# A change to a kernel

A Trainium2 kernel in raw Bass. Each change is traced through the code before it is run; then its result is given, and at the end why.

## The inputs

From the reference program:

~~~python
kernel_name = 'mk_conv_attn_hybrid_d2_conv_nchw384_r2_262ab9'
~~~

The reference program's inputs, by name, type and shape:

~~~text
x: float32 [32, 192, 32, 32]
L0_conv_w_qkv: float32 [576, 192]
L0_conv_b_qkv: float32 [576]
L0_conv_temperature: float32 [8, 1, 1]
L0_conv_w_proj: float32 [192, 192]
L0_conv_b_proj: float32 [192]
L1_attn_Wq: float32 [192, 192]
L1_attn_Wk: float32 [192, 192]
L1_attn_Wv: float32 [192, 192]
L1_ffn_W1: float32 [768, 192]
L1_ffn_b1: float32 [768]
L1_ffn_W2: float32 [192, 768]
L1_ffn_b2: float32 [192]
~~~

## The kernel

This version passes the check below. Parts that the changes do not touch are left out, as marked.

~~~python
from contextlib import ExitStack
import numpy as np
import concourse.bass as bass
from concourse import mybir
F32 = mybir.dt.float32
F16 = mybir.dt.float16
BF16 = mybir.dt.bfloat16
ALU = mybir.AluOpType
ACT = mybir.ActivationFunctionType
AX = mybir.AxisListType
RMAX = bass.bass_isa.ReduceOp.max
RADD = bass.bass_isa.ReduceOp.add
P = 128
C = 192
CH = C // 2
NTOK = 1024
TT = NTOK // P
XH = 8
XD = C // XH
NH = 6
D = C // NH
HID = 4 * C
MH = HID // P
NGROUPS = 5
LN_EPS = 1e-5
Q_EPS = 1e-5
QB = 128.0
NORM_EPS2 = 1e-24
MASKED = -1e30
WTOP = 16.0
UNITS = NH * TT
KI = UNITS // 3
GROUP = 6
TILES = [(1, 7), (3, 5), (0, 6), (2, 4)]
AHEAD = 3
PV_AT = (8, 11)
BATCH = 4
NBI = KI // BATCH
SUMS = 4
MAXES = 16
OT_AT, BACK_AT = 18, 19
RING = 4
STACKS = 8 * 16
def qtile(n):
    return TILES[n // 6 % 4][n % 2]
def triple_of(n):
    return 2 * (n // 6) + n % 2
def unit_of(k, hh):
    return 6 * (k // 2) + k % 2 + 2 * hh
def last_slot(images):
    return 12 * (NBI * images - 1) + BACK_AT
def triples_at(images, slot):
    return [k for k in range(KI * images) if 6 * (k // 2) + PV_AT[k % 2] == slot]
def batches_at(images, slot, at):
    return [j for j in range(NBI * images) if 12 * j + at == slot]
def batch_tiles(j):
    return sorted(qtile(unit_of(k, 0)) for k in range(BATCH * j, BATCH * j + BATCH))
def place(k):
    return batch_tiles(k // BATCH).index(qtile(unit_of(k, 0)))
def sum_col(n):
    k = triple_of(n)
    return 3 * (BATCH * (k // BATCH % SUMS) + place(k)) + n % 6 // 2
def transposed(images):
    out = []
    for slot in range(last_slot(images) + 1):
        m = slot - AHEAD
        if 0 <= m < UNITS * images:
            out += [(slot, "p", m, c0, min(4, qtile(m) + 1 - c0)) for c0 in range(0, qtile(m) + 1, 4)]
        out += [(slot, "o", j, 0, 0) for j in batches_at(images, slot, BACK_AT)]
    return out
CHUNKS = {images: transposed(images) for images in (2, GROUP)}
PT_IMG = len(CHUNKS[2]) // 4
assert all(len(c) == 2 * PT_IMG * images for images, c in CHUNKS.items())
STEPS = ["xt0", "xt1", "xt2", "xt3", "g0", "g1", "wg0", "wg1", "na", "rb", "u", "mt", "t0", "t1", "t2", "t3",
         "z0", "z1", "z2", "z3", "qk0", "qk1", "qk2", "qk3", "qk4", "qk5", "v0", "v1", "v2", "v3"]
FREES = {"wg0": 2, "wg1": 2, "mt": 2}
LN_PER = 26
XSOFT = 9
FRONT_STEPS = len(STEPS)
NEEDS = {"g0": "xt3", "wg0": "g1", "na": "wg1", "mt": "u", "t0": "mt", "qk0": "z3"}
def bank_of(step):
    return STEPS.index(step) % 2
def freed(step):
    i = STEPS.index(step)
    return sum(FREES.get(s, 1) for s in STEPS[i % 2:i + 1:2])
FRONT_FREES = [freed(STEPS[-2]), freed(STEPS[-1])]
assert FRONT_STEPS % 2 == 0
SLOTS = {"xt0": 0, "xt1": 1, "xt2": 2, "xt3": 4, "g0a": 5, "g0": 6, "g1a": 7, "g1": 8, "wg0": 9, "wg1": 10,
# ... lines 89 to 91 left out
SMALL_SLOTS = {"norms": 12, "rdiag": 13, "logits": 16, "xexp": 17, "attn": 17.5, "ln_stats0": 22, "ln_stats1": 25,
               "ln_norm0": 27, "ln_norm1": 28, "ln_round0": 28.5, "ln_round1": 29}
def hybrid_kernel(nc, x, wa, wb, wv, wpt, bp, temp, w3, w1, b1, w2, b2, out):
    B = x.shape[0]
    GS = B // NGROUPS
    assert GS == GROUP and B - NGROUPS * GS == 2
    ctx = ExitStack()
    with ctx:
        def sb(name, shape, dt=F32):
            return ctx.enter_context(nc.sbuf_tensor(name, shape, dt))
        def sem(name):
            return ctx.enter_context(nc.semaphore(name))
        ident = sb("ident", [P, P])
        ident16 = sb("ident16", [P, P], F16)
# ... lines 106 to 110 left out
        WT = sb("WT", [CH + 1, 2, 2 * C])
        WV = sb("WV", [CH, 2, C + 1])
        WPT = sb("WPT", [CH, 2, C])
        IADD = sb("IADD", [CH + 1, 2, C])
# ... lines 115 to 124 left out
        mrs = sb("mrs", [P, TT])
        negone = sb("negone", [P, TT])
        sc = sb("sc", [P, 64])
        X = sb("X", [CH + 1, 2, NTOK])
        XT = sb("XT", [P, TT, C + 1])
        Z = XT[:, :, 0:C]
        zt = sb("zt", [P, 3, NTOK], F16)
        small = zt[:, :, :].rearrange("p a b -> p (a b)").bitcast(F32)
        G = small[0:CH + 1, 0:2 * (C + 1)].rearrange("p (a b) -> p a b", a=2)
        TK = small[0:CH + 1, 386:386 + 2 * C].rearrange("p (a b) -> p a b", a=2)
        U = small[0:CH, 770:770 + 2 * C].rearrange("p (a b) -> p a b", a=2)
        LOG = small[0:CH, 1154:1154 + 2 * CH].rearrange("p (a b) -> p a b", a=2)
        NK = sb("NK", [CH, 4])
        RD = sb("RD", [CH, 2, CH])
        ATT = RD
        MT = sb("MT", [CH + 1, 2, C])
        hi_z = sb("hi_z", [P, 3 * NTOK], F16)
        QKH = hi_z[:, :].rearrange("p (a b) -> p a b", a=3)
        zcat = hi_z[:, :].rearrange("p (a b) -> p a b", a=TT)
        PROD = hi_z[0:CH + 1, :].bitcast(F32)[:, 0:4 * C].rearrange("p (a b) -> p a b", a=2)
        T0 = sb("T0", [P, 2, TT, C])
        QS0 = sb("QS0", [P, NH, NTOK], F16)
        KS0 = sb("KS0", [P, NH, NTOK], F16)
        V0 = sb("V0", [P, TT, C])
        odd = sb("odd", [P, GS * 3 * NTOK if GS * 3 * NTOK > 18432 else 18432], F16)
        QS1 = odd[:, 0:6144].rearrange("p (a b) -> p a b", a=NH)
        KS1 = odd[:, 6144:12288].rearrange("p (a b) -> p a b", a=NH)
        QKL = odd[:, 12288:15360].rearrange("p (a b) -> p a b", a=3)
        V1 = odd[:, 15360:18432].bitcast(F32).rearrange("p (a b) -> p a b", a=TT)
        QS, KS, V = [QS0, QS1], [KS0, KS1], [V0, V1]
        Z2 = odd[:, 0:GS * 3 * NTOK].rearrange("p (b h j n) -> p b h j n", b=GS, h=2, j=3)
        Y2 = odd[:, 0:GS * 3 * NTOK].bitcast(F32).rearrange("p (b h n) -> p b h n", b=GS, h=2)
        T1 = sb("T1", [P, GS, TT, C])
        BF = T1[:, GS - 1, 0:4, :].rearrange("p t c -> p (t c)")
        T1H = T1[:, :, :, :].rearrange("p b (h t) c -> p b h (t c)", h=2)
        work = sb("work", [P, 9216])
        PS = [work[:, 0:1024].rearrange("p (a b) -> p a b", a=2), work[:, 1024:3072].rearrange("p (a b) -> p a b", a=2)]
        PTS = [work[:, 3072:5120].rearrange("p (a b) -> p a b", a=RING),
               work[:, 5120:9216].rearrange("p (a b) -> p a b", a=RING)]
        H = work[:, 0:512 * MH].rearrange("p (m n) -> p m n", m=MH)
        HS = work[:, 512 * MH:512 * 3 * MH].bitcast(F16).rearrange("p (h s m n) -> p h s m n", h=2, s=2, m=MH)
        OS = work[0:CH, 0:4096].rearrange("p (s c n) -> p s c n", s=4, c=2)
        OT = work[:, 4096:4096 + 4 * 4 * C].rearrange("p (s n) -> p s n", s=4)
# ... lines 168 to 170 left out
        stats = sb("stats", [P, TT, 6])
        mv = sb("mv", [P, TT, 2])
        rstd = sb("rstd", [P, TT])
# ... lines 174 to 193 left out
        S = ctx.enter_context(nc.psum_tensor("S", [P, 2, 1024], F32))
        PT = [ctx.enter_context(nc.psum_tensor(f"PT{i}", [P, 512], F32)) for i in range(2)]
        OUT = ctx.enter_context(nc.psum_tensor("OUT", [P, 512], F32))
        FR = ctx.enter_context(nc.psum_tensor("FR", [P, 512], F32))
        FB = [FR[:, :], S[:, 0, 512:1024]]
        Y = [S[:, i // 2, 512 * (i % 2):512 * (i % 2) + 512] for i in range(4)]
        ZP = [FR[:, :], OUT[:, :]]
# ... lines 201 to 218 left out
        stacked = [sem(f"stacked{i}") for i in range(2)]
        scores_full = sem("scores_full")
        max_made = sem("max_made")
        exp_made = sem("exp_made")
# ... lines 223 to 225 left out
        oT_made = sem("oT_made")
        t1_step = sem("t1_step")
        ln2_step = sem("ln2_step")
        rstd2_made = sem("rstd2_made")
        z2lo_made = sem("z2lo_made")
        z2t_full = sem("z2t_full")
        z2t_made = sem("z2t_made")
        y1_full = sem("y1_full")
        z2_normed = sem("z2_normed")
        z2_rounded = sem("z2_rounded")
# ... lines 236 to 254 left out
        def groups(e, body, tail):
            with e.Fori(0, NGROUPS) as g:
                body(g)
                tail(g)
        LAST = NGROUPS
        def after(g, u, per, n):
            return g * (GS * per) + (u * per + n)
        def wait_freed(e, g, u, step, less=0):
            b = bank_of(step)
            e.wait_ge(front_free[b], after(g, u, FRONT_FREES[b], freed(step) - less))
        def fronts_at(slot, run, parts, fronts):
            for u in range(fronts):
                for name, at in parts:
                    if UNITS * u + int(at) == slot:
                        run(name, u)
        def by_act(i, chunk):
            return chunk[1] == "p" and chunk[3] > 0
        def pt_copy(eng, copy, g, images, i):
            _, _, m, c0, k = CHUNKS[images][i]
            eng.wait_ge(pt_full[i % 2], after(g, 0, PT_IMG, i // 2 + 1))
            if m >= 2 * RING:
                eng.wait_ge(pv_made, after(g, 0, KI, triple_of(m - 2 * RING) + 1))
            copy(PTS[m % 2][:, m // 2 % RING, P * c0:P * (c0 + k)], PT[i % 2][:, 0:P * k]).then_inc(pt_free[i % 2], 1)
        def chunks_at(images, slot):
            return [(i, c) for i, c in enumerate(CHUNKS[images]) if c[0] == slot]
        def alone(e):
            e.sem_inc(passed, 1)
        block = ctx.enter_context(nc.Block())
        @block.sync
        def _(sp):
# ... lines 285 to 290 left out
            def load_x(b):
                sp.dma_start(X[0:CH, :, :], x[b].rearrange("(c p) n -> p c n", p=CH)).then_inc(x_in, 16)
            def front(g, u, more):
                if more:
                    sp.wait_ge(front_full, after(g, u, FRONT_STEPS, STEPS.index("t3") + 1))
                    load_x(g * GS + (u + 1))
                sp.wait_ge(qklo_made, after(g, u, 6, 6))
                for grp in range(2):
                    for r, stack, srcs in ((grp, QS, (QKH, QKL, QKH, QKL)), (2 + grp, KS, (QKH, QKH, QKL, QKL))):
                        for part in range(4):
                            sp.dma_start(stack[u % 2][32 * part:32 * part + 32, 3 * grp:3 * grp + 3, :],
                                         srcs[part][32 * r:32 * r + 32, :, :]).then_inc(stacked[grp], 16)
            def store(b, s, n):
                hf = s % 2
                sp.wait_ge(os_made, n)
                sp.dma_start(out[b].rearrange("(c p) n -> p c n", p=CH)[:, :, 512 * hf:512 * hf + 512],
                             OS[:, s, :, :]).then_inc(stored[s], 16)
# ... lines 308 to 314 left out
            def body(g):
                for u in range(GS):
                    front(g, u + 1, True)
            def group_tail(g):
                with sp.Fori(0, GS // 2) as b2:
                    for s in range(4):
                        store(g * GS + b2 * 2 + s // 2, s, g * (2 * GS) + b2 * 4 + (s + 3))
# ... lines 322 to 328 left out
        def _(pool):
# ... lines 330 to 350 left out
            pool.affine_select(out=bm, in_=bm, compare_op=ALU.is_ge, fill=MASKED, base=XD - 1,
                               pattern=[[0, 2], [XD, CH // XD], [0, XD]], channel_multiplier=-1).then_inc(cst_made, 1)
            pool.tensor_copy(ident16[:, :], ident[:, :]).then_inc(cst_made, 1)
            pool.tensor_copy(identb[:, :], ident[:, :]).then_inc(cst_made, 1)
            pool.wait_ge(prep, 3)
# ... lines 356 to 360 left out
            def front(g, u):
                pool.wait_ge(norm2_made, after(g, u, 1, 1))
                pool.tensor_tensor(NK[:, :], NK[:, :], halfneg[0:CH, 0:4], ALU.pow).then_inc(rnorm_made, 1)
                pool.wait_ge(ln_step, after(g, u, LN_PER, 16))
                pool.tensor_tensor(rstd[:, :], mv[:, :, 1], epst[:, :], ALU.add).then_inc(rstd_made, 1)
                pool.wait_ge(rstd_made, after(g, u, 2, 1))
                pool.tensor_tensor(rstd[:, :], rstd[:, :], halfneg[:, 0:TT], ALU.pow).then_inc(rstd_made, 1)
                for hf in range(2):
                    pool.wait_ge(ln_step, after(g, u, LN_PER, 25 + hf))
                    ts = slice(4 * hf, 4 * hf + 4)
                    pool.tensor_tensor(zcat[:, ts, C:2 * C], Z[:, ts, :], zcat[:, ts, 0:C],
                                       ALU.subtract).then_inc(zlo_made, 1)
            front(0, 0)
            def body(g):
                for u in range(GS):
                    front(g, u + 1)
            def group_tail(g):
                with pool.Fori(0, GS) as b:
                    ab = pool.snap(g * GS + b)
                    pool.wait_ge(ln2_step, ab * 16 + 16)
                    pool.wait_ge(z2_normed, ab * 8 + 8)
                    pool.tensor_tensor(rstd[:, :], mv[:, :, 1], epst[:, :], ALU.add).then_inc(rstd2_made, 1)
                    pool.tensor_tensor(mrs[:, :], mv[:, :, 0], negone[:, :], ALU.mult).then_inc(rstd2_made, 1)
                    pool.wait_ge(rstd2_made, ab * 4 + 1)
                    pool.tensor_tensor(rstd[:, :], rstd[:, :], halfneg[:, 0:TT], ALU.pow).then_inc(rstd2_made, 1)
                    pool.wait_ge(rstd2_made, ab * 4 + 3)
                    pool.tensor_tensor(mrs[:, :], mrs[:, :], rstd[:, :], ALU.mult).then_inc(rstd2_made, 1)
                    for hf in range(2):
                        pool.wait_ge(z2_rounded, ab * 2 + (hf + 3))
                        ts = slice(4 * hf, 4 * hf + 4)
                        pool.tensor_tensor(zcat[:, ts, C:2 * C], Z[:, ts, :], zcat[:, ts, 0:C],
                                           ALU.subtract).then_inc(z2lo_made, 1)
                pool.wait_ge(max1_step, (g + 1) * (GS * MH + 1) + MH)
                alone(pool)
                pool.partition_all_reduce(gam1, run1, P, RMAX).then_inc(gam1_made, 1)
                pool.wait_ge(max2_step, (g + 1) * (GS * 2 + 1))
                alone(pool)
                pool.partition_all_reduce(gam2, run2, P, RMAX).then_inc(gam2_made, 1)
            groups(pool, body, group_tail)
            front(LAST, 1)
        @block.tensor
        def _(pe):
# ... lines 403 to 407 left out
            def front_part(name, g, u):
                FR = FB[bank_of({"g0a": "g0", "g1a": "g1"}.get(name, name))]
                if name not in ("g0", "g1"):
                    step = {"g0a": "g0", "g1a": "g1"}.get(name, name)
                    i = STEPS.index(step)
                    if i >= 2:
                        wait_freed(pe, g, u, STEPS[i - 2])
                    elif u:
                        wait_freed(pe, g, u - 1, STEPS[i - 2])
                    if step in NEEDS:
                        wait_freed(pe, g, u, NEEDS[step])
# ... lines 419 to 472 left out
                elif name.startswith("qk"):
                    i = int(name[2:])
                    m, hf = i // 2, i % 2
                    for j in range(3):
                        for w in (W3h, W3l):
                            last = mm(FR, w[:, j, P * m:P * m + P], zt[:, j, 512 * hf:512 * hf + 512],
                                      start=(j == 0 and w is W3h), stop=(j == 2 and w is W3l))
                else:
                    k = int(name[1:])
                    for t in range(2):
                        for j in range(3):
                            for w in (W3h, W3l):
                                last = mm(FR[:, C * t:C * t + C], zt[:, j, (2 * k + t) * P:(2 * k + t + 1) * P],
                                          w[:, j, 2 * C:3 * C], start=(j == 0 and w is W3h),
                                          stop=(j == 2 and w is W3l))
                last.then_inc(front_full, 1)
            def turn_z(bank, k):
                v = bank.bitcast(F16).rearrange("p (j n) -> p j n", j=4)
                for t in range(2):
                    for j in range(3):
                        last = tr(v[:, j, P * t:P * t + P], zcat[:, 2 * k + t, P * j:P * j + P], ident16[:, :])
                return last
            pe.sem_inc(ot_full, 4)
            pe.sem_inc(y2_full, 4)
            pe.sem_inc(z2t_full, 4)
            pe.sem_inc(z2lo_made, 2)
            for name in SLOTS:
                front_part(name, 0, 0)
            def attention(g, images, fronts):
                for n in range(last_slot(images) + 1):
                    if n < UNITS * images:
                        u, h, qt = n // UNITS, 3 * (n % UNITS // 24) + n % 6 // 2, qtile(n)
                        if n % 24 == 0:
                            pe.wait_ge(stacked[n % UNITS // 24], after(g, u, STACKS, STACKS))
                        if n >= 2:
                            pe.wait_ge(exp_made, after(g, 0, UNITS, n - 1))
                        q = QS[u % 2][:, h, P * qt:P * qt + P]
                        w = P * (qt + 1)
                        for c0 in range(0, w, 512):
                            mm(S[:, n % 2, c0:min(w, c0 + 512)], q, KS[u % 2][:, h, c0:min(w, c0 + 512)],
                               start=True, stop=c0 + 512 < w)
                        mm(S[:, n % 2, w - P:w], identb[:, :], causal[:, :], start=False,
                           stop=True).then_inc(scores_full, 1)
                    for i, (_, kind, m, c0, k) in chunks_at(images, n):
                        bank = PT[i % 2]
                        if kind == "p" and c0 == 0:
                            pe.wait_ge(exp_made, after(g, 0, UNITS, m + 1))
                        if kind == "p":
                            if i >= 2:
                                pe.wait_ge(pt_free[i % 2], after(g, 0, PT_IMG, i // 2))
                            for j in range(c0, c0 + k):
                                last = tr(bank[:, P * (j - c0):P * (j - c0) + P], PS[m % 2][:, m // 2 % 2, P * j:P * j + P],
                                          ident[:, :])
                            last.then_inc(pt_full[i % 2], 1)
                    for k in triples_at(images, n):
                        u, grp, qt = k // KI, k % KI // 8, qtile(unit_of(k, 0))
                        done = [i for i, c in enumerate(CHUNKS[images]) if c[1] == "p" and c[2] <= unit_of(k, 2)]
                        for b in range(2):
                            pe.wait_ge(pt_free[b], after(g, 0, PT_IMG, max(i for i in done if i % 2 == b) // 2 + 1))
                        if k % KI == 0:
                            for step in STEPS[-2:]:
                                wait_freed(pe, g, u, step)
                        if k and k % BATCH == 0:
                            pe.wait_ge(oT_made, after(g, 0, NBI, k // BATCH))
                        o = P * place(k)
                        for j in range(qt + 1):
                            for hh in range(3):
                                h = 3 * grp + hh
                                last = mm(OUT[32 * hh:32 * hh + 32, o:o + P],
                                          V[u % 2][:, j, D * h:D * h + D], PTS[k % 2][:, unit_of(k, hh) // 2 % RING, P * j:P * j + P],
                                          start=(j == 0), stop=(j == qt), tile_position=(0, 32 * hh))
                        last.then_inc(pv_made, 1)
                    for i, (_, kind, j, _, _) in chunks_at(images, n):
                        if kind == "o":
                            pe.wait_ge(pt_free[i % 2], after(g, 0, PT_IMG, i // 2))
                            pe.wait_ge(oT_made, after(g, 0, NBI, j + 1))
                            for q in range(BATCH):
                                last = tr(PT[i % 2][:, CH * q:CH * q + CH], oT[:, P * q:P * q + P],
                                          ident[0:CH, 0:CH])
                            last.then_inc(pt_full[i % 2], 1)
                    fronts_at(n, lambda name, u: front_part(name, g, u + 1), SLOTS.items(), fronts)
            def ffn1(rhs, bank, i):
                for j in range(3):
                    last = mm(bank, W1b[:, j, P * (i % 6):P * (i % 6) + P], rhs[:, j, :],
                              start=(j == 0), stop=(j == 2))
                return last
            def turn_out(src, hf):
                for c in range(2):
                    for t in range(4):
                        o = 512 * c + P * t
                        last = tr(S[0:CH, hf, o:o + P], src(t, c), ident[:, :])
                return last
            def body(g):
                attention(g, GS, GS)
            def group_tail(g):
                nb = g + 1
                pe.wait_ge(t1_step, nb * (GS * 3 * NBI))
                for i in range(2):
                    pe.wait_ge(front_free[i], nb * (GS * FRONT_FREES[i]) + FRONT_FREES[i])
                for st in stacked:
                    pe.wait_ge(st, nb * (GS * STACKS) + STACKS)
                alone(pe)
                def turn_z2(ab, k):
                    if k % 2 == 0:
                        pe.wait_ge(z2lo_made, ab * 2 + (k // 2 + 3))
                    if k >= 2:
                        pe.wait_ge(z2t_made, ab * 4 + (k - 1))
                    turn_z(ZP[k % 2], k).then_inc(z2t_full, 1)
                def y1(b, ab, ab1):
                    for m in range(MH):
                        if m == 0:
                            pe.wait_ge(z2t_made, ab * 4 + 4)
                            alone(pe)
                        pe.wait_ge(max1_step, ab * MH + g + (m + MH - 1))
                        alone(pe)
                        for hf in range(2):
                            bank = S[:, m % 2, 512 * hf:512 * hf + 512]
                            mm(bank, B1S[:, P * m:P * m + P], onesb[:, :].broadcast_to([P, 512]), start=True, stop=False)
                            for j in range(3):
                                last = mm(bank, W1b[:, j, P * m:P * m + P], Z2[:, b, hf, j, :], start=False, stop=(j == 2))
                        last.then_inc(y1_full, 1)
                        if ab1 is not None and 1 <= m <= 4:
                            turn_z2(ab1, m - 1)
                for k in range(4):
                    turn_z2(g * GS, k)
                with pe.Fori(0, GS - 1) as b:
                    ab = pe.snap(g * GS + b)
                    y1(b, ab, pe.snap(ab + 1))
                y1(GS - 1, g * GS + (GS - 1), None)
                pe.wait_ge(max1_step, nb * (GS * MH) + g + MH)
                alone(pe)
                def y(b, ab, hf):
                    for m in range(MH):
                        i = MH * hf + m
                        pe.wait_ge(gelu_made, ab * 12 + (i + 1))
                        ffn1(Z2[:, b, hf], Y[i % 4], m).then_inc(y_full, 1)
                def y2(ab, hf):
                    pe.wait_ge(hlo_made, ab * MH + 3 * (hf + 2))
                    alone(pe)
                    for tp in range(2 * hf, 2 * hf + 2):
                        pe.wait_ge(y2_made, ab * 4 + (tp + 1))
                        for t in range(2):
                            o = P * (2 * (tp % 2) + t)
                            for m in range(MH):
                                for part in range(2):
                                    last = mm(PT[tp % 2][:, C * t:C * t + C], HS[:, hf, part, m, o:o + P], W2b[:, m, :],
                                              start=(m == 0 and part == 0), stop=(m == MH - 1 and part == 1))
                        last.then_inc(y2_full, 1)
                y(0, g * GS, 0)
                with pe.Fori(0, GS - 1) as b:
# ... lines 623 to 631 left out
                with pe.Fori(0, GS // 2) as b2:
                    ab = pe.snap(g * GS + b2 * 2)
                    for s in range(4):
                        pe.wait_ge(o_step, ab * 4 + (4 * (s // 2) + s % 2 + 3))
                        pe.wait_ge(os_made, ab * 2 + (s + 1))
                        turn_out(lambda t, c: OT[:, s, C * t + CH * c:C * t + CH * c + CH], s % 2).then_inc(ot_full, 1)
                pe.wait_ge(os_made, nb * (2 * GS) + 2)
            groups(pe, body, group_tail)
            attention(LAST, 2, 1)
            pe.wait_ge(t1_step, B * 3 * NBI)
            for u in range(2):
                for hf in range(2):
                    pe.wait_ge(os_made, 2 * GS * LAST + 2 * u + hf + 1)
                    turn_out(lambda t, c: T1[:, u, 4 * hf + t, CH * c:CH * c + CH], hf).then_inc(ot_full, 1)
        @block.scalar
        def _(act):
            A = nc.scalar.activation
# ... lines 649 to 654 left out
            def front_part(name, g, u):
                f = u % 2
                FR = FB[bank_of(name)] if name in STEPS else None
                if name in ("g0a", "g1a", "na", "rb"):
                    return
                if name == "xexp":
                    act.wait_ge(xsoft, after(g, u, XSOFT, 6))
                    for j in range(2):
                        A(ATT[:, j, :], LOG[:, j, :], ACT.Exp, bias=xmax[:, j:j + 1],
                          accum_out=xsum[:, j:j + 1]).then_inc(xexp_made, 1)
                    return
                if name not in STEPS or name == "mt":
                    return
                act.wait_ge(front_full, after(g, u, FRONT_STEPS, STEPS.index(name) + 1))
                if name.startswith("xt"):
                    k = int(name[2:])
                    o = A(XT[:, 2 * k:2 * k + 2, :], FR[:, 0:2 * (C + 1)].rearrange("p (t c) -> p t c", t=2), ACT.Copy)
                elif name in ("g0", "g1"):
                    c, m = int(name[1]), CH + 1 - int(name[1])
                    o = A(G[0:m, c, :], FR[0:m, 0:C + 1], ACT.Copy)
                elif name in ("wg0", "wg1"):
                    c, m = int(name[2]), CH + 1 - int(name[2])
                    wait_freed(act, g, u, name, 1)
                    o = A(TK[0:m, c, :], FR[0:m, C:2 * C], ACT.Copy)
                elif name == "u":
                    o = A(U[:, :, :], FR[0:CH, 0:2 * C].rearrange("p (a b) -> p a b", a=2), ACT.Copy)
                elif name[0] == "t":
                    k = int(name[1:])
                    o = A(T0[:, f, 2 * k:2 * k + 2, :], FR[:, 0:2 * C].rearrange("p (a b) -> p a b", a=2), ACT.Copy)
                elif name[0] == "z":
                    k = int(name[1:])
                    v = FR.bitcast(F16).rearrange("p (j n) -> p j n", j=4)
                    o = A(zt[:, :, 256 * k:256 * k + 256], v[:, 0:3, :], ACT.Copy)
                elif name.startswith("qk"):
                    i = int(name[2:])
                    A(QKH[:, i // 2, 512 * (i % 2):512 * (i % 2) + 512], FR, ACT.Copy,
                      scale=qkback).then_inc(qkhi_made, 1)
                    return
                else:
                    k = int(name[1:])
                    o = A(V[f][:, 2 * k:2 * k + 2, :], FR[:, 0:2 * C].rearrange("p (a b) -> p a b", a=2), ACT.Copy,
                          scale=vback)
                o.then_inc(front_free[bank_of(name)], 1)
            order = list(SLOTS.items()) + [("xexp", SMALL_SLOTS["xexp"])]
            order.sort(key=lambda a: a[1])
            for name, _ in order:
                front_part(name, 0, 0)
            def attention(g, images, fronts):
                for n in range(last_slot(images) + 1):
                    for j in batches_at(images, n, OT_AT):
                        act.wait_ge(pv_made, after(g, 0, KI, BATCH * (j + 1)))
                        if j >= 1:
                            act.wait_ge(t1_step, after(g, 0, 3 * NBI, 3 * (j - 1) + 2))
                        A(oT[:, :], OUT[0:CH, :], ACT.Copy).then_inc(oT_made, 1)
                    if n < UNITS * images:
                        act.wait_ge(max_made, after(g, 0, UNITS, n + 1))
                        if n >= 4:
                            i = max(i for i, c in enumerate(CHUNKS[images]) if c[1] == "p" and c[2] == n - 4)
                            act.wait_ge(pt_full[i % 2], after(g, 0, PT_IMG, i // 2 + 1))
                        w = P * (qtile(n) + 1)
                        A(PS[n % 2][:, n // 2 % 2, 0:w], S[:, n % 2, 0:w], ACT.Exp, bias=nmax[:, n % MAXES:n % MAXES + 1],
                          accum_out=rowsum[:, sum_col(n):sum_col(n) + 1]).then_inc(exp_made, 1)
                    for i, c in chunks_at(images, n):
                        if by_act(i, c):
                            pt_copy(act, lambda o, x: A(o, x, ACT.Copy), g, images, i)
                    fronts_at(n, lambda name, u: front_part(name, g, u + 1), order, fronts)
            def put_out(s, full):
                act.wait_ge(ot_full, full)
                A(OS[:, s, :, :], S[0:CH, s % 2, :].rearrange("p (c n) -> p c n", c=2), ACT.Copy).then_inc(os_made, 1)
            def body(g):
                attention(g, GS, GS)
            def group_tail(g):
                def norm_z2(b, ab):
                    act.wait_ge(rstd2_made, ab * 4 + 4)
                    act.wait_ge(z2lo_made, ab * 2 + 2)
                    act.wait_ge(z2t_full, ab * 4 + 4)
                    for hf in range(2):
                        alone(act)
                        for t in range(4 * hf, 4 * hf + 4):
                            A(Z[:, t, :], T1[:, b, t, :], ACT.Identity, bias=mrs[:, t:t + 1],
                              scale=rstd[:, t:t + 1]).then_inc(z2_normed, 1)
                        act.wait_ge(z2_normed, ab * 8 + (4 * hf + 12))
                        alone(act)
                        A(zcat[:, 4 * hf:4 * hf + 4, 0:C], Z[:, 4 * hf:4 * hf + 4, :], ACT.Copy).then_inc(z2_rounded, 1)
                def put_z2(b, ab):
                    for k in range(4):
                        act.wait_ge(z2t_full, ab * 4 + (k + 5))
                        alone(act)
                        zv = ZP[k % 2].bitcast(F16).rearrange("p (j n) -> p j n", j=4)
                        A(Z2[:, b, k // 2, :, 256 * (k % 2):256 * (k % 2) + 256], zv[:, 0:3, :],
                          ACT.Copy).then_inc(z2t_made, 1)
                with act.Fori(0, GS) as b:
                    ab = act.snap(g * GS + b)
                    norm_z2(b, ab)
                    put_z2(b, ab)
                act.wait_ge(quant1_step, (g + 1) * 4)
                with act.Fori(0, GS) as b:
                    ab = act.snap(g * GS + b)
                    for i in range(12):
                        act.wait_ge(y_full, ab * 12 + (i + 1))
                        if i % 2 == 0:
                            act.wait_ge(hlo_made, ab * MH + (i // 2 + 1))
                        A(H[:, i % MH, :], Y[i % 4], ACT.Gelu, bias=rb1[:, i % MH:i % MH + 1],
                          scale=r1).then_inc(gelu_made, 1)
                        if i % MH == 4:
                            hf = i // MH
                            act.wait_ge(gelu_made, ab * 12 + (MH * hf + 8))
                            alone(act)
                            act.wait_ge(y2_full, ab * 4 + (2 * hf + 2))
                            A(HS[:, hf, 0, 2:4, :], H[:, 2:4, :], ACT.Copy).then_inc(hhi_copied, 1)
                with act.Fori(0, GS // 2) as b2:
                    a2 = act.snap(g * (GS // 2) + b2)
                    for s in range(4):
                        act.wait_ge(stored[s], a2 * 16 + 16)
                        put_out(s, a2 * 4 + (s + 5))
                for s in range(4):
                    act.wait_ge(stored[s], (g + 1) * (GS // 2 * 16) + 16)
# ... lines 772 to 777 left out
        def _(dve):
# ... lines 779 to 794 left out
            def link(ins):
                chain[0] += 1
                ins.then_inc(prep, 1)
                dve.wait_ge(prep, chain[0])
# ... lines 799 to 827 left out
            v.memset(X[CH:CH + 1, 0, :], 1.0).then_inc(w_ready, 1)
            def layer_norm(src, step, step_base, rs_sem, rs_value, part, tiles=range(TT)):
                if part == "stats":
                    for t in tiles:
                        v.bn_stats(stats[:, t, :], src(t)).then_inc(step, 1)
                    for i, t in enumerate(tiles):
                        dve.wait_ge(step, step_base + (2 * tiles[0] + i + 1))
                        alone(dve)
                        v.bn_aggr(mv[:, t, :], stats[:, t, :]).then_inc(step, 1)
                elif part == "norm":
                    dve.wait_ge(rs_sem, rs_value)
# ... lines 839 to 841 left out
                else:
                    dve.wait_ge(step, step_base + 16 + tiles[-1] + 1)
                    ts = slice(tiles[0], tiles[-1] + 1)
                    v.tensor_copy(zcat[:, ts, 0:C], Z[:, ts, :]).then_inc(step, 1)
            def front_part(name, g, u):
                f = u % 2
                step = {"norms": "na", "logits": "rb"}.get(name, name)
                FR, free = (FB[bank_of(step)], front_free[bank_of(step)]) if step in STEPS else (None, None)
                if name in ("wg0", "wg1"):
                    c, m = int(name[2]), CH + 1 - int(name[2])
                    if name == "wg0" and u:
                        for st in stacked:
                            dve.wait_ge(st, after(g, u, STACKS, 0))
                    dve.wait_ge(front_full, after(g, u, FRONT_STEPS, STEPS.index(name) + 1))
                    v.tensor_tensor(PROD[0:m, c, :], FR[0:m, 0:2 * C], WT[0:m, c, :], ALU.mult).then_inc(free, 1)
                elif name == "norms":
                    dve.wait_ge(front_full, after(g, u, FRONT_STEPS, STEPS.index("na") + 1))
                    v.tensor_scalar(NK[:, :], FR[0:CH, C:C + 4], NORM_EPS2, None, ALU.max).then_inc(norm2_made, 1)
                    v.tensor_copy(LOG, FR[0:CH, 256:256 + C].rearrange("p (a b) -> p a b", a=2)).then_inc(free, 1)
# ... lines 861 to 865 left out
                elif name == "logits":
                    dve.wait_ge(front_full, after(g, u, FRONT_STEPS, STEPS.index("rb") + 1))
                    dve.wait_ge(xsoft, after(g, u, XSOFT, 2))
                    for j in range(2):
# ... lines 870 to 884 left out
                elif name == "mt":
                    dve.wait_ge(front_full, after(g, u, FRONT_STEPS, STEPS.index("mt") + 1))
                    for c in range(2):
                        m = CH + 1 - c
# ... lines 889 to 910 left out
            dve.wait_ge(bias_parts_in, 48)
            tops = BF.bitcast(BF16).rearrange("p (n two) -> p n two", two=2)[:, :, 1]
            link(v.tensor_tensor(BF[64:P, :], BF[64:P, :], tops[64:P, :], ALU.subtract))
            link(v.tensor_tensor(BF[96:P, :], BF[96:P, :], tops[96:P, :], ALU.subtract))
            link(v.tensor_copy(B1S[:, :], tops))
            later = sorted([(name, at + name.startswith("qk")) for name, at in order], key=lambda a: a[1])
            def add_to_t1(g, i, j):
                base = after(g, 0, 3 * NBI, 3 * j)
                dve.wait_ge(pt_full[i % 2], after(g, 0, PT_IMG, i // 2 + 1))
                n = 3 * BATCH
                u, grp, qts = j // NBI, j % NBI // 2, batch_tiles(j)
                ts, cols = slice(qts[0], qts[-1] + 1, 2), slice(CH * grp, CH * grp + CH)
                t1 = T1[:, u, ts, cols]
                v.reciprocal(rsums[:, :], rowsum[:, n * (j % SUMS):n * (j % SUMS) + n]).then_inc(t1_step, 1)
                dve.wait_ge(t1_step, base + 1)
                v.tensor_tensor(t1.rearrange("p t (h d) -> p t h d", h=3),
                                PT[i % 2][:, 0:BATCH * CH].rearrange("p (t h d) -> p t h d", t=BATCH, h=3),
                                rsums[:, :].rearrange("p (t h) -> p t h", t=BATCH).unsqueeze(3).broadcast_to(
                                    [P, BATCH, 3, D]), ALU.mult).then_inc(t1_step, 1)
                dve.wait_ge(t1_step, base + 2)
                dve.sem_inc(pt_free[i % 2], 1)
                v.tensor_tensor(t1, t1, T0[:, u % 2, ts, cols], ALU.add).then_inc(t1_step, 1)
            def attention(g, images, fronts):
                for n in range(last_slot(images) + 2):
                    if n < UNITS * images:
                        dve.wait_ge(scores_full, after(g, 0, UNITS, n + 1))
                        v.tensor_reduce(nmax[:, n % MAXES:n % MAXES + 1], S[:, n % 2, 0:P * (qtile(n) + 1)], AX.X, ALU.max,
                                        negate=True).then_inc(max_made, 1)
                    for i, c in chunks_at(images, n):
                        if c[1] == "p" and not by_act(i, c):
                            pt_copy(dve, v.tensor_copy, g, images, i)
                    for i, c in chunks_at(images, n):
                        if c[1] == "o":
                            add_to_t1(g, i, c[2])
                    fronts_at(n, lambda name, u: front_part(name, g, u + 1), later, fronts)
            def body(g):
                attention(g, GS, GS)
            def group_tail(g):
                nb = g + 1
                for st in stacked:
                    dve.wait_ge(st, nb * (GS * STACKS) + STACKS)
                def stats2(b, tiles):
                    for t in tiles:
                        v.bn_stats(stats[:, t, :], T1[:, b, t, :]).then_inc(ln2_step, 1)
                def aggregate2(ab):
                    dve.wait_ge(z2_normed, ab * 8 + 8)
                    dve.wait_ge(ln2_step, ab * 16 + 8)
                    alone(dve)
                    for t in range(TT):
                        v.bn_aggr(mv[:, t, :], stats[:, t, :]).then_inc(ln2_step, 1)
                def max_y1(b, ab, m):
                    dve.wait_ge(y1_full, ab * MH + (m + 1))
                    alone(dve)
                    v.tensor_reduce(gm1[:, b, m:m + 1], S[:, m % 2, :], AX.X, ALU.max,
                                    apply_absolute_value=True).then_inc(max1_step, 1)
                for b in range(2):
                    if b:
                        dve.wait_ge(ln2_step, g * (GS * 16) + 16)
                    stats2(b, range(TT))
                    aggregate2(g * GS + b)
                with dve.Fori(0, GS - 2) as b:
                    ab = dve.snap(g * GS + b)
                    for m in range(MH):
                        max_y1(b, ab, m)
                        if m == 1:
                            dve.wait_ge(ln2_step, ab * 16 + 32)
                            alone(dve)
                        if 1 <= m <= 2:
                            stats2(dve.snap(b + 2), range(4 * m - 4, 4 * m))
                        if m == 3:
                            aggregate2(dve.snap(ab + 2))
                for b in range(GS - 2, GS):
                    for m in range(MH):
                        max_y1(b, g * GS + b, m)
                dve.wait_ge(max1_step, nb * (GS * MH) + g + MH)
                v.tensor_reduce(run1, gm1[:, :, :], AX.XY, ALU.max).then_inc(max1_step, 1)
                dve.wait_ge(gam1_made, nb)
                q0 = g * 4
                v.tensor_scalar(ge, gam1, Q_EPS, None, ALU.add).then_inc(quant1_step, 1)
# ... lines 990 to 1011 left out
                def put_y2(b, ab, hf):
                    for tp in range(2 * hf, 2 * hf + 2):
                        dve.wait_ge(y2_full, ab * 4 + (tp + 5))
                        o = 2 * C * (tp % 2)
                        v.tensor_tensor(Y2[:, b, tp // 2, o:o + 2 * C].rearrange("p (a c) -> p a c", a=2),
                                        PT[tp % 2][:, 0:2 * C].rearrange("p (a c) -> p a c", a=2),
                                        B2[:, :].unsqueeze(1).broadcast_to([P, 2, C]), ALU.add).then_inc(y2_made, 1)
                def max_y2(b, ab, hf):
                    dve.wait_ge(y2_made, ab * 4 + (2 * hf + 4))
                    alone(dve)
                    v.tensor_reduce(gm[:, b, hf:hf + 1], Y2[:, b, hf], AX.X, ALU.max,
                                    apply_absolute_value=True).then_inc(max2_step, 1)
# ... lines 1024 to 1037 left out
                max_y2(GS - 1, ab, 1)
                dve.wait_ge(max2_step, nb * (2 * GS) + g)
                v.tensor_reduce(run2, gm[:, :, :], AX.XY, ALU.max).then_inc(max2_step, 1)
                dve.wait_ge(gam2_made, nb)
                q0 = g * 5
                v.tensor_scalar(ge2, gam2, Q_EPS, None, ALU.add).then_inc(quant2_step, 1)
# ... lines 1044 to 1065 left out
def kernel(x, L0_conv_w_qkv, L0_conv_b_qkv, L0_conv_temperature, L0_conv_w_proj, L0_conv_b_proj, L1_attn_Wq,
# ... lines 1067 to 1072 left out
    B = x.shape[0]
# ... lines 1074 to 1093 left out
    args = [nc.dram_tensor(k, a.shape, F32, kind="ExternalInput").ap() for k, a in arrays.items()]
    out = nc.dram_tensor("out_y", (B, C, NTOK), F32, kind="ExternalOutput").ap()
# ... lines 1096 to 1099 left out
~~~

## The check

Each version is built for the chip and then run in the instruction-level simulator with its race detector on. The run must end, and the outputs must be finite and agree with the reference within bounds. A version can fail by a data race, a semaphore race, a deadlock, NaN or inf, wrong values, a read of memory that it has not written, or a refusal by the build. The simulator fills memory that was never written with NaN and refuses most reads of bytes that still belong to an earlier tile. The race detector takes semaphore waits and drains, with what follows from them, as order. Queue order serves between TensorE's matmuls and transposes, except in the row-tile case below; on another engine it does not order a compute instruction's write after an earlier compute instruction's read, whatever the distance. It also counts as data races, when nothing orders them, two engines on one PSUM bank and 32-partition quadrant, reads included; two matmuls from different row tiles of one tiling mode into one bank and quadrant; and two Pool instructions in which different Q7 cores both read or both write the same 16 partitions, the cores being counted from each operand's start partition. A wait on an engine's compute instruction covers its earlier compute instructions. Most reads of SBUF or PSUM bytes last written under another tensor's name are refused, padding included.

## Change 1, to the kernel above

~~~diff
--- before.py
+++ after.py
@@ -41,6 +41,8 @@
 OT_AT, BACK_AT = 18, 19
 RING = 4
 STACKS = 8 * 16
+EARLY = {270: "stats0", 271: "stats1", 272: "aggregate", 277: "norm0", 278: "norm1", 283: "next_stats0",
+         284: "next_stats1", 285: "next_aggregate", 286: "turn0", 287: "turn1", 288: "turn2", 289: "turn3"}
 def qtile(n):
     return TILES[n // 6 % 4][n % 2]
 def triple_of(n):
@@ -152,6 +154,7 @@
         QKL = odd[:, 12288:15360].rearrange("p (a b) -> p a b", a=3)
         V1 = odd[:, 15360:18432].bitcast(F32).rearrange("p (a b) -> p a b", a=TT)
         QS, KS, V = [QS0, QS1], [KS0, KS1], [V0, V1]
+        zcat0 = odd[:, 6144:9216].rearrange("p (a b) -> p a b", a=TT)
         Z2 = odd[:, 0:GS * 3 * NTOK].rearrange("p (b h j n) -> p b h j n", b=GS, h=2, j=3)
         Y2 = odd[:, 0:GS * 3 * NTOK].bitcast(F32).rearrange("p (b h n) -> p b h n", b=GS, h=2)
         T1 = sb("T1", [P, GS, TT, C])
@@ -375,8 +378,7 @@
                 for u in range(GS):
                     front(g, u + 1)
             def group_tail(g):
-                with pool.Fori(0, GS) as b:
-                    ab = pool.snap(g * GS + b)
+                def ln2(ab, zc):
                     pool.wait_ge(ln2_step, ab * 16 + 16)
                     pool.wait_ge(z2_normed, ab * 8 + 8)
                     pool.tensor_tensor(rstd[:, :], mv[:, :, 1], epst[:, :], ALU.add).then_inc(rstd2_made, 1)
@@ -388,8 +390,11 @@
                     for hf in range(2):
                         pool.wait_ge(z2_rounded, ab * 2 + (hf + 3))
                         ts = slice(4 * hf, 4 * hf + 4)
-                        pool.tensor_tensor(zcat[:, ts, C:2 * C], Z[:, ts, :], zcat[:, ts, 0:C],
+                        pool.tensor_tensor(zc[:, ts, C:2 * C], Z[:, ts, :], zc[:, ts, 0:C],
                                            ALU.subtract).then_inc(z2lo_made, 1)
+                ln2(g * GS, zcat0)
+                with pool.Fori(1, GS) as b:
+                    ln2(pool.snap(g * GS + b), zcat)
                 pool.wait_ge(max1_step, (g + 1) * (GS * MH + 1) + MH)
                 alone(pool)
                 pool.partition_all_reduce(gam1, run1, P, RMAX).then_inc(gam1_made, 1)
@@ -486,11 +491,11 @@
                                           w[:, j, 2 * C:3 * C], start=(j == 0 and w is W3h),
                                           stop=(j == 2 and w is W3l))
                 last.then_inc(front_full, 1)
-            def turn_z(bank, k):
+            def turn_z(bank, k, zc=zcat):
                 v = bank.bitcast(F16).rearrange("p (j n) -> p j n", j=4)
                 for t in range(2):
                     for j in range(3):
-                        last = tr(v[:, j, P * t:P * t + P], zcat[:, 2 * k + t, P * j:P * j + P], ident16[:, :])
+                        last = tr(v[:, j, P * t:P * t + P], zc[:, 2 * k + t, P * j:P * j + P], ident16[:, :])
                 return last
             pe.sem_inc(ot_full, 4)
             pe.sem_inc(y2_full, 4)
@@ -551,6 +556,15 @@
                                           ident[0:CH, 0:CH])
                             last.then_inc(pt_full[i % 2], 1)
                     fronts_at(n, lambda name, u: front_part(name, g, u + 1), SLOTS.items(), fronts)
+                    if images == GS and EARLY.get(n, "").startswith("turn"):
+                        k = int(EARLY[n][-1])
+                        if k < 2:
+                            wait_freed(pe, g, GS, STEPS[k - 2])
+                            pe.wait_ge(z2lo_made, after(g, 0, 2, 3))
+                        else:
+                            pe.wait_ge(z2lo_made, after(g, 0, 2, 4))
+                            pe.wait_ge(z2t_made, after(g, 0, 4, k - 1))
+                        turn_z(FB[k % 2], k, zcat0).then_inc(z2t_full, 1)
             def ffn1(rhs, bank, i):
                 for j in range(3):
                     last = mm(bank, W1b[:, j, P * (i % 6):P * (i % 6) + P], rhs[:, j, :],
@@ -566,7 +580,8 @@
                 attention(g, GS, GS)
             def group_tail(g):
                 nb = g + 1
-                pe.wait_ge(t1_step, nb * (GS * 3 * NBI))
+                pe.wait_ge(exp_made, nb * (GS * UNITS))
+                pe.wait_ge(oT_made, nb * (GS * NBI))
                 for i in range(2):
                     pe.wait_ge(front_free[i], nb * (GS * FRONT_FREES[i]) + FRONT_FREES[i])
                 for st in stacked:
@@ -593,8 +608,6 @@
                         last.then_inc(y1_full, 1)
                         if ab1 is not None and 1 <= m <= 4:
                             turn_z2(ab1, m - 1)
-                for k in range(4):
-                    turn_z2(g * GS, k)
                 with pe.Fori(0, GS - 1) as b:
                     ab = pe.snap(g * GS + b)
                     y1(b, ab, pe.snap(ab + 1))
@@ -699,6 +712,19 @@
             order.sort(key=lambda a: a[1])
             for name, _ in order:
                 front_part(name, 0, 0)
+            def norm_z2(b, ab, hf, zc):
+                alone(act)
+                for t in range(4 * hf, 4 * hf + 4):
+                    A(Z[:, t, :], T1[:, b, t, :], ACT.Identity, bias=mrs[:, t:t + 1],
+                      scale=rstd[:, t:t + 1]).then_inc(z2_normed, 1)
+                act.wait_ge(z2_normed, ab * 8 + (4 * hf + 12))
+                alone(act)
+                A(zc[:, 4 * hf:4 * hf + 4, 0:C], Z[:, 4 * hf:4 * hf + 4, :], ACT.Copy).then_inc(z2_rounded, 1)
+            def put_z2(b, ab, k, bank):
+                act.wait_ge(z2t_full, ab * 4 + (k + 5))
+                alone(act)
+                zv = bank.bitcast(F16).rearrange("p (j n) -> p j n", j=4)
+                A(Z2[:, b, k // 2, :, 256 * (k % 2):256 * (k % 2) + 256], zv[:, 0:3, :], ACT.Copy).then_inc(z2t_made, 1)
             def attention(g, images, fronts):
                 for n in range(last_slot(images) + 1):
                     for j in batches_at(images, n, OT_AT):
@@ -718,35 +744,27 @@
                         if by_act(i, c):
                             pt_copy(act, lambda o, x: A(o, x, ACT.Copy), g, images, i)
                     fronts_at(n, lambda name, u: front_part(name, g, u + 1), order, fronts)
+                    if images == GS and EARLY.get(n, "").startswith("norm"):
+                        act.wait_ge(rstd2_made, after(g, 0, 4, 4))
+                        norm_z2(0, g * GS, int(EARLY[n][-1]), zcat0)
+                    if images == GS and EARLY.get(n, "").startswith("turn"):
+                        k = int(EARLY[n][-1])
+                        put_z2(0, g * GS, k, FB[k % 2])
             def put_out(s, full):
                 act.wait_ge(ot_full, full)
                 A(OS[:, s, :, :], S[0:CH, s % 2, :].rearrange("p (c n) -> p c n", c=2), ACT.Copy).then_inc(os_made, 1)
             def body(g):
                 attention(g, GS, GS)
             def group_tail(g):
-                def norm_z2(b, ab):
+                with act.Fori(1, GS) as b:
+                    ab = act.snap(g * GS + b)
                     act.wait_ge(rstd2_made, ab * 4 + 4)
                     act.wait_ge(z2lo_made, ab * 2 + 2)
                     act.wait_ge(z2t_full, ab * 4 + 4)
                     for hf in range(2):
-                        alone(act)
-                        for t in range(4 * hf, 4 * hf + 4):
-                            A(Z[:, t, :], T1[:, b, t, :], ACT.Identity, bias=mrs[:, t:t + 1],
-                              scale=rstd[:, t:t + 1]).then_inc(z2_normed, 1)
-                        act.wait_ge(z2_normed, ab * 8 + (4 * hf + 12))
-                        alone(act)
-                        A(zcat[:, 4 * hf:4 * hf + 4, 0:C], Z[:, 4 * hf:4 * hf + 4, :], ACT.Copy).then_inc(z2_rounded, 1)
-                def put_z2(b, ab):
+                        norm_z2(b, ab, hf, zcat)
                     for k in range(4):
-                        act.wait_ge(z2t_full, ab * 4 + (k + 5))
-                        alone(act)
-                        zv = ZP[k % 2].bitcast(F16).rearrange("p (j n) -> p j n", j=4)
-                        A(Z2[:, b, k // 2, :, 256 * (k % 2):256 * (k % 2) + 256], zv[:, 0:3, :],
-                          ACT.Copy).then_inc(z2t_made, 1)
-                with act.Fori(0, GS) as b:
-                    ab = act.snap(g * GS + b)
-                    norm_z2(b, ab)
-                    put_z2(b, ab)
+                        put_z2(b, ab, k, ZP[k % 2])
                 act.wait_ge(quant1_step, (g + 1) * 4)
                 with act.Fori(0, GS) as b:
                     ab = act.snap(g * GS + b)
@@ -914,6 +932,15 @@
             link(v.tensor_tensor(BF[96:P, :], BF[96:P, :], tops[96:P, :], ALU.subtract))
             link(v.tensor_copy(B1S[:, :], tops))
             later = sorted([(name, at + name.startswith("qk")) for name, at in order], key=lambda a: a[1])
+            def stats2(b, tiles):
+                for t in tiles:
+                    v.bn_stats(stats[:, t, :], T1[:, b, t, :]).then_inc(ln2_step, 1)
+            def aggregate2(ab):
+                dve.wait_ge(z2_normed, ab * 8 + 8)
+                dve.wait_ge(ln2_step, ab * 16 + 8)
+                alone(dve)
+                for t in range(TT):
+                    v.bn_aggr(mv[:, t, :], stats[:, t, :]).then_inc(ln2_step, 1)
             def add_to_t1(g, i, j):
                 base = after(g, 0, 3 * NBI, 3 * j)
                 dve.wait_ge(pt_full[i % 2], after(g, 0, PT_IMG, i // 2 + 1))
@@ -943,31 +970,27 @@
                         if c[1] == "o":
                             add_to_t1(g, i, c[2])
                     fronts_at(n, lambda name, u: front_part(name, g, u + 1), later, fronts)
+                    if images == GS and n in EARLY:
+                        part = EARLY[n].removeprefix("next_")
+                        b = int(part != EARLY[n])
+                        if part == "stats0" and b:
+                            dve.wait_ge(ln2_step, after(g, 0, 16, 16))
+                            alone(dve)
+                        if part.startswith("stats"):
+                            stats2(b, range(4 * int(part[-1]), 4 * int(part[-1]) + 4))
+                        elif part == "aggregate":
+                            aggregate2(g * GS + b)
             def body(g):
                 attention(g, GS, GS)
             def group_tail(g):
                 nb = g + 1
                 for st in stacked:
                     dve.wait_ge(st, nb * (GS * STACKS) + STACKS)
-                def stats2(b, tiles):
-                    for t in tiles:
-                        v.bn_stats(stats[:, t, :], T1[:, b, t, :]).then_inc(ln2_step, 1)
-                def aggregate2(ab):
-                    dve.wait_ge(z2_normed, ab * 8 + 8)
-                    dve.wait_ge(ln2_step, ab * 16 + 8)
-                    alone(dve)
-                    for t in range(TT):
-                        v.bn_aggr(mv[:, t, :], stats[:, t, :]).then_inc(ln2_step, 1)
                 def max_y1(b, ab, m):
                     dve.wait_ge(y1_full, ab * MH + (m + 1))
                     alone(dve)
                     v.tensor_reduce(gm1[:, b, m:m + 1], S[:, m % 2, :], AX.X, ALU.max,
                                     apply_absolute_value=True).then_inc(max1_step, 1)
-                for b in range(2):
-                    if b:
-                        dve.wait_ge(ln2_step, g * (GS * 16) + 16)
-                    stats2(b, range(TT))
-                    aggregate2(g * GS + b)
                 with dve.Fori(0, GS - 2) as b:
                     ab = dve.snap(g * GS + b)
                     for m in range(MH):
~~~

### Trace

1. Hunks in order.
- `EARLY`: maps slots 270 to 289 of a six-image attention to LN2 parts.
- `zcat0 = odd[:, 6144:9216]`: a fp16 view inside `KS1`.
- Pool: `ln2(ab, zc)`, with image 0 of a group peeled off to `zcat0` and `Fori(1, GS)` for the rest on `zcat`.
- PE: `turn_z` takes `zc`; turns 0 to 3 of image 0 go into attention on `FB[k % 2]`. In the tail, the `t1_step` wait becomes waits on `exp_made` and `oT_made`, and the four `turn_z2(g * GS, k)` are removed.
- ACT: `norm_z2` and `put_z2` are lifted; image 0 runs at slots 277, 278 and 286 to 289; the tail loop starts at 1.
- DVE: `stats2` and `aggregate2` for images 0 and 1 run at slots 270 to 285; the tail loop over two images is removed.

2. Slots. `UNITS` is 48, `KI` 16 and `NBI` 4, so `last_slot(6)` is 12*23+19 = 295 and every EARLY slot is visited. The `images == GS` test keeps them out of the final two-image attention.

3. Does `zcat0` overwrite live keys? `KS1` starts at 6144 with 1024 per head, so 6144:9216 is heads 0 to 2. Image 5 (odd) uses these in units 240 to 263. ACT at slot 277 has waited `max_made` for unit 277, and DVE issued that after waiting `scores_full` for it, so the PE reads are finished. The front of image 6 stacks into `QS0`/`KS0`. Closed by `act.wait_ge(max_made, ...)`.

4. Does early `Z2` overwrite live data? For b=0 it covers 0:3072, which is `QS1` heads 0 to 2, also dead after unit 263. Only b=2 covers 6144:9216, after the image 0 turns have been issued and finished. Closed.

5. Is `FB[1] = S[:, 0, 512:1024]` hit by scores? Even units use tiles 1, 3, 0, 2, so w is at most 512, and even units own `S[:, 0]`. Odd units write `S[:, 1]`. Turns 0 and 1 wait for v2 and v3 of image 6 to be freed; turns 2 and 3 wait `z2t_made` 1 and 2. The slots of v2 and v3 are in omitted lines 89 to 91, so that placement stays unchecked. `y1` at m=0 waits `z2t_made` at `ab * 4 + 4` before writing S. On the printed lines this closes.

6. Counts at g=0. `z2t_full` is seeded with 4, so `put_z2` waits 5 to 8 and the turns bring it there. `z2lo_made` is seeded with 2, and the turns wait 3 and 4, which Pool supplies after `z2_rounded`. `ln2_step` has 16 after slot 272 and 32 after 285; the tail loop at b=0 waits `ab * 16 + 32`. ACT's wait in slot 286 follows its own copies for that slot, so PE can reach turn 0. No cycle appears.

7. Shared small buffers. SMALL_SLOTS puts the front's last rounding at 240+29 = 269, before 270. The rounding's wait on the norm steps covers the older `bn_aggr` reads of `stats`. Pool's write of `rstd` waits `ln2_step` 16, which covers DVE's earlier norm reads. `next_aggregate` waits `z2_normed` 16, and ACT's norms waited `rstd2_made` 4, so Pool's reads of `mv` are over. ACT's write of `Z` at 277 waits `rstd2_made` 4, behind Pool's front subtraction. Closed.

8. Does PE losing the `t1_step` wait expose anything? S needs the exps done (`exp_made`, all 288), and OUT needs its last copy (`oT_made`, all 24). PT is rewritten only in `y2`, after `gelu_made`. ACT's gelus follow the `quant1_step` wait, and DVE issues those steps after its last `add_to_t1`. DVE's maxima of S precede the exps. Closed.

9. Which waits moved relative to the DVE tail's `stacked` wait? DVE's tail still opens with:
`dve.wait_ge(st, nb * (GS * STACKS) + STACKS)`
Previously, all LN2 work of the group came after it: stats2, aggregate2, Pool's `rstd2_made`, then ACT's first write to `zcat`. Now images 0 and 1 are aggregated at slots 272 and 285, ahead of it. Image 0 is safe in this respect, as it uses `zcat0`. Image 1 goes to `zcat`.

10. What else lives in `zcat`? `QKH` and `zcat` are both views of the whole of `hi_z`. The front of image 6 makes ACT write `QKH` in its qk steps. After `qklo_made`, SP then issues DMAs with
`srcs[part][32 * r:32 * r + 32, :, :]).then_inc(stacked[grp], 16)`
which read `QKH` into `QS0`/`KS0` for the next group's first image. Their end is told only by `stacked`, which for g=0 must reach 6*128+128 = 896.

11. Is ACT's first `zcat` write, tail trip b=1, ordered after those DMAs? With g=0, ab=1 it waits:
- `rstd2_made` 8. Pool's `ln2(1, zcat)` supplies this after `ln2_step` 32 and `z2_normed` 16. DVE reached 32 at slot 285, before its tail's `stacked` wait; ACT's own slots 277 and 278 supply the other.
- `z2lo_made` 4, from Pool's image 0 subtractions.
- `z2t_full` 8, from PE's slots 286 to 289, before PE's tail `stacked` wait.
- `z2_normed`, from ACT itself.
Then `A(zc[:, 4 * hf:4 * hf + 4, 0:C], ...)` writes columns 0:192 of each 384-wide token row in `hi_z`, on all partitions.

12. Could another wait carry the order? PE's attention waits `stacked` at `n % 24 == 0`, for images 0 to 5 only: at most 5*128+128 = 768. DVE's `wg0` wait for image 6 asks for 6*128+0 = 768, the stacks through image 5. ACT's slots 290 to 295 wait `pt_full`, `pv_made` and `t1_step`, which do not stem from image 6's stacks. Pool's printed front and `ln2` have no `stacked` wait. PE's tail wait for 896 comes before `y1(0)` and its `turn_z2`, but that turn itself needs Pool's `z2lo_made` 5 for image 1, which follows ACT's write. So it cannot order the write. DVE's omitted qk split lines precede the DMAs through `qklo_made` and cannot supply their completion at slot 285.

13. Would time alone close it? SP may have finished before ACT leaves slot 295, but the Trainium skill's DMA page says that only the full completion semaphore shows a DMA done. The detector takes waits as order, and there is no path from image 6's `stacked` to ACT's write. Pool's `zcat[:, ts, C:2 * C]` write for image 1 has the same gap.

14. Weighing. Views, counts, banks and small buffers close on the printed lines, apart from the hidden v slots. The unclosed access is ACT's write of `zcat` for image 1 against SP's DMA reads of `QKH` in the same `hi_z`, first met in the tail of group 0 and present on every schedule as a missing order. The forecast is a data race.

Verdict before the run: it fails with a data race (chance of passing: 10 in 100).

### Result

The version failed with a data race.

~~~text
RaceCondition: Single-core race (core 0)
WRITE(hi_z) without proper synchronization with prior op READ(hi_z) that updates stacked0 to 816, but this WRITE only waited on stacked0 >= 768. The prior op is SDMA packets on HWDGE queue of SP (qSPDynamicHW) engines 0,1,2,3,4,5,6,7,8,9,10,11,12,13,14,15 (#120 on engine 0).
Prior Instruction I-262 :  SP DMACopy out=[dt.float16@QS0_set+393216:[[6144, 32], [1, 3072]]] in=[dt.float16@hi_z_set:[[3072, 32], [1, 3072]]] queue=qSPDynamicHW mode=Copy oob_is_err=True cce_op=AluOpType.bypass single_packet=False ant_dge_precooked=False  update:S[stacked0]+=16
Current Instruction I-14467 : ACT Activation out=[dt.float16@hi_z_set:[[3072, 128], [384, 4], [1, 192]]] in=[dt.float32@XT_set:[[1544, 128], [193, 4], [1, 192]], 0, 1, 0] func=ActivationFunctionType.Copy  update:S[z2_rounded]++1
~~~

## Trying a fix

Steps 9 to 13 found this fault. The write is `A(zc[:, 4 * hf:4 * hf + 4, 0:C], ...)` on `zcat`, the prior reader is SP's `QKH` copy for the next group's first image: it brings `stacked0` to 816, past the 768 ACT knows of. ACT must wait for 896.

~~~diff
--- before.py
+++ after.py
@@ -757,4 +757,6 @@
                 attention(g, GS, GS)
             def group_tail(g):
+                for st in stacked:
+                    act.wait_ge(st, (g + 1) * (GS * STACKS) + STACKS)
                 with act.Fori(1, GS) as b:
                     ab = act.snap(g * GS + b)
~~~

Both `stacked` waits precede ACT's first `zcat` write, and Pool's writes follow through `z2_rounded`, so both kinds are ordered after the copies out of `QKH`. For g=0 the count is 768+128 = 896, which SP reaches without anything from ACT's tail, so no cycle appears. Later stack increments need ACT's next qk steps and are ordered after the wait. Image 0 keeps its early slots. The remaining risk is a later fault that the first stop hid. Chance of passing: 84 in 100.

The patched version passed the check.

The run confirms that the order from the stacks to ACT's `zcat` copies was what the check missed; the patched version was not run on a chip. The patch cures the fault and keeps the early slots. It gives up one overlap: image 1's `Z` normalisation, which touches no `hi_z`, now waits too. Pool's write needed no wait of its own. The two waits were not tested one by one. The instructions that raise `qklo_made` and the starting count of `z2_rounded` are on left-out lines, so what the try says of the stack increments and of Pool's writes rests partly on code not shown.

## Why change 1 failed

The check's rule decides: waits and what follows from them are order, so a compute instruction's write needs a path that shows the earlier DMA read done, here from the full `stacked` counts. Before the change, DVE's tail wait stood ahead of `aggregate2`, and Pool's `rstd2_made` carried it to ACT.

On a chip the hazard is real: by the Trainium skill's DMA page, late stacks could read overwritten Q/K. Whether timing would expose it: not run.

The trace in hindsight. Steps 9 to 12 decided it and hold: the early aggregation left the `stacked` wait behind, and no other wait carried the full count. Step 13's Pool gap is real in the failing version; the patched version closes it through ACT's new wait and `z2_rounded`. Step 5 rested on the left-out v slots. The patched version keeps the early turns, so that doubt, and those closed in steps 3, 4 and 8, raise no fault in the simulator.

To carry over. When work is moved ahead of a wait at the head of a tail, list every buffer which that wait protected through other engines, aliases of DMA sources included, and recheck that each later access that conflicts is still ordered after what the wait stood for; for a DMA that is its full count.
